# A change to a kernel

A Trainium2 kernel in raw Bass. Each change is traced through the code before it is run; then its result is given, and at the end why.

## The inputs

From the reference program:

~~~python
kernel_name = 'mk_gnn_resnorm_d4_gnn_r32_6e6a53'
~~~

The reference program's inputs, by name, type and shape:

~~~text
x: float32 [3125, 16]
src: int32 [103125]
dst: int32 [103125]
edge_attr_16: float32 [103125, 16]
edge_attr_8: float32 [103125, 8]
edge_type_230: int32 [103125]
edge_type_8: int32 [103125]
node_vec1: float32 [3125, 1]
L1_gnn_W1: float32 [8, 16, 32]
L1_gnn_root1: float32 [16, 32]
L1_gnn_b1: float32 [32]
L1_gnn_W2: float32 [8, 32, 16]
L1_gnn_root2: float32 [32, 16]
L1_gnn_b2: float32 [16]
L2_gnn_rel_weight: float32 [230, 16, 16]
L2_gnn_loop_weight: float32 [16, 16]
L2_gnn_rel_emb: float32 [230, 16]
L3_gnn_W_msg_tp: float32 [16, 8, 16]
L3_gnn_W_msg_lin: float32 [16, 16]
L3_gnn_W_upd_tp: float32 [16, 16, 16]
L3_gnn_W_upd_lin: float32 [16, 16]
~~~

## The kernel

This version passes the check below. Parts that the changes do not touch are left out, as marked.

~~~python
from contextlib import ExitStack
import concourse.bass as bass
from concourse import mybir
F32 = mybir.dt.float32
BF16 = mybir.dt.bfloat16
I32 = mybir.dt.int32
ALU = mybir.AluOpType
ACT = mybir.ActivationFunctionType
AX_X = mybir.AxisListType.X
RMAX = bass.bass_isa.ReduceOp.max
P = 128
N_NODES = 3125
N_EDGES = 103125
NW = -(-N_NODES // P)
T = -(-N_EDGES // P)
G = 13
NG = T // G
assert T % G == 0 and NG % 2 == 0
ON_CHIP = {"l1a": 4}
FEED = 3
MAX_ON = max(ON_CHIP.values())
RUN = 3
RUNS = -(-G // RUN)
D = 16
# ... lines 25 to 27 left out
A8 = 8
BANK = 512
# ... lines 30 to 33 left out
F = D + 1
# ... lines 35 to 49 left out
CH = (TAB + D) // 8
# ... lines 51 to 62 left out
NHALF = 2 * NG
SUB_MAX = 7
# ... lines 65 to 73 left out
def build(nc, x, dst, src, src_flat, dst_flat, first_flat, tile_first, attr16, attr8, rel230, rel8, w1, root1, b1, w2,
          root2, b2, relw, loopw, relemb, wz, lin_diag, upd_diag, ulin_diag, out):
    x_table = nc.dram_tensor("x_table", [P * NW, D], F32, kind="Internal").ap()
    y_table = nc.dram_tensor("y_table", [P * NW * R1, D], F32, kind="Internal").ap()
    t_table = nc.dram_tensor("t_table", [P * NW * R2, D], F32, kind="Internal").ap()
    z_nodes = nc.dram_tensor("z_nodes", [P * NW, D], F32, kind="Internal").ap()
    near_rows = nc.dram_tensor("near_rows", [P, T], BF16, kind="Internal").ap()
    window_rows = nc.dram_tensor("window_rows", [P, T], BF16, kind="Internal").ap()
# ... lines 82 to 84 left out
    with ctx:
        def sb(name, shape, dt=F32):
            return ctx.enter_context(nc.sbuf_tensor(name, shape, dt))
        def sem(name):
            return ctx.enter_context(nc.semaphore(name))
        edge_keys = sb("edge_keys", [P, 6 * T])
        rel_f, rel230_f, dst_key, dst_blk, dst_key0, dst_blk0 = [edge_keys[:, i * T:(i + 1) * T] for i in range(6)]
        first_off0 = sb("first_off0", [P, NG, RUNS], I32)
        select0 = sb("select0", [BN0, P + SHIFT0])
        inv_rel = sb("inv_rel", [P, NW, R1])
        inv_T = sb("inv_T", [NB_HALF, 2, P])
        src_lane = sb("src_lane", [P, T])
        src_win = sb("src_win", [P, T])
        src_row = sb("src_row", [P, T])
        src_blk8 = sb("src_blk8", [P, T])
        first_off_z = sb("first_off_z", [P, NG, RUNS], I32)
        count_c = sb("count_c", [P, BLK8], BF16)
        gather_row = sb("gather_row", [P, T], I32)
        first_off = sb("first_off", [P, NG, RUNS], I32)
        big = sb("big", [P, T * D])
        weights_big = sb("weights_big", [P, TAB + D])
# ... lines 106 to 112 stand in the diff
        sq_e = sb("sq_e", [P, G, D])
        msg = sb("msg", [P, 2, G, D + 1])
        col = {n: sb("e_" + n, [P, G]) for n in ("ss", "ssc", "z", "t", "rz", "u", "a", "q", "f")}
        count = sb("count", [P, 2 * P])
        select = sb("select", [P, R1 + 1, P + SHIFT])
        lane = sb("lane", [P, P])
        part = sb("part", [P, 1])
        ident = sb("ident", [P, P])
        zeros = sb("zeros", [P, BANK])
        flag = sb("flag", [P, 4])
        flag_i = sb("flag_i", [P, 1], I32)
        tick = sb("tick", [P, 1])
        part_i = sb("part_i", [P, 3], I32)
        part_f = sb("part_f", [P, 3 + R1])
        w1_sb = sb("w1_sb", [P, H1])
# ... lines 128 to 149 left out
        acc = ctx.enter_context(nc.psum_tensor("acc", [P, 7 * BANK], F32))
        misc = ctx.enter_context(nc.psum_tensor("misc", [P, BANK], F32))
# ... lines 152 to 168 left out
        attr8_sb = big[:, 0:T * A8].rearrange("p (t d) -> p t d", d=A8)
# ... lines 170 to 172 left out
        late = T * A8
# ... lines 174 to 176 left out
        product = big[:, late + 5200:late + 5200 + SUB_MAX * P]
# ... lines 178 to 183 left out
        tail = [edge_keys[:, s * 2240 + 1792:s * 2240 + 1792 + SUB_MAX * P // 2].bitcast(BF16) for s in range(2)]
        assert 2 * 2240 <= 6 * T
        ends = 0
# ... lines 187 to 193 left out
        hot_dst = [select[:, :, :].rearrange("p r e -> p (r e)")[:, s * G * P // 2:(s + 1) * G * P // 2].bitcast(BF16)
                   for s in range(2)]
        msg_pre = [rows[:, s, :, :].rearrange("p k d -> p (k d)")[:, 0:SUB_MAX * D] for s in range(2)]
        msg_l3 = [msg[:, s, :, :].rearrange("p k d -> p (k d)")[:, 0:SUB_MAX * D] for s in range(2)]
        hot8 = [hot_small[:, s * SUB_MAX * LO8:(s + 1) * SUB_MAX * LO8] for s in range(2)]
        own = T * A8
# ... lines 200 to 209 left out
        flat_i = hot_flat[:, 0:T].bitcast(I32)
        flat_b = hot_flat[:, T:T + T // 2].bitcast(BF16)
        own_flat = 2 * T
        dst_flat_i = hot_flat[:, own_flat:own_flat + T].bitcast(I32)
        first_flat_i = big[:, 0:T].bitcast(I32)
        near_b = rows[:, :, :, :].rearrange("p s k d -> p (s k d)")[:, 0:T // 2].bitcast(BF16)
        window_b = msg[:, :, :, :].rearrange("p s k d -> p (s k d)")[:, 0:T // 2].bitcast(BF16)
        near_row = [hot_flat[:, s * G * P:s * G * P + G * P // 2].bitcast(BF16) for s in range(2)]
        window_row = [hot_flat[:, s * G * P + G * P // 2:(s + 1) * G * P].bitcast(BF16) for s in range(2)]
        int_a = moving[:, 0, 0:T].bitcast(I32)
        int_b = moving[:, 0, T:2 * T].bitcast(I32)
        int_c = moving[:, 0, 2 * T:3 * T].bitcast(I32)
        int_d = moving[:, 0, 3 * T:4 * T].bitcast(I32)
        int_e = moving[:, 1, 0:T].bitcast(I32)
        int_t = moving[:, 1, T:2 * T].bitcast(I32)
        flt_w = moving[:, 1, 2 * T:3 * T]
        flt_t = moving[:, 1, 3 * T:4 * T]
        flt_u = moving[:, 1, T:2 * T]
        s_edges = sem("edges_loaded")
        s_attr16 = sem("attr16_loaded")
        s_weights = sem("weights_loaded")
        s_attr8 = sem("attr8_loaded")
        s_consts = sem("constants_ready")
        s_iota = sem("iotas_ready")
        s_violation = sem("violation_ready")
        s_allviol = sem("violation_reduced")
        s_flag = sem("flag_ready")
        s_dve = sem("vector_step")
        s_toact = sem("node_operand_ready")
# ... lines 239 to 252 stand in the diff
        s_used = {ph: sem(f"messages_used_{ph}") for ph in PH}
        s_wready = {ph: sem(f"wide_ready_{ph}") for ph in PH}
        s_wused = {ph: sem(f"wide_used_{ph}") for ph in PH}
        s_step = {ph: sem(f"message_step_{ph}") for ph in PH}
        s_summed = sem("sums_complete")
        s_sumread = sem("sums_read")
        s_norm = sem("squared_norms_ready")
        s_tanh = sem("tanh_ready")
        s_stat = sem("table_operand_ready")
        s_tabps = sem("table_product_ready")
        s_ev_a = sem("table_evacuated_by_scalar")
# ... lines 264 to 269 stand in the diff
        s_zrest = sem("z_rest_ready")
        s_zmid = sem("z_mid_ready")
        s_zlow = sem("z_low_ready")
        s_wz = sem("window_one_hot_ready")
        s_wzused = sem("window_one_hot_used")
        s_zg = sem("z_gathered")
        s_prod = sem("z_times_attr_ready")
        s_pre = sem("message_sum_ready")
        s_silu = sem("message_silu_ready")
        s_hot8 = sem("src_low_one_hot_ready")
        s_spread = sem("spread_message_ready")
        s_rest = sem("spread_rest_ready")
        s_tail = sem("spread_tail_ready")
        s_away = sem("src_block_distance_ready")
# ... lines 284 to 305 left out
        def pairs(eng, body, peel=2, tail=0):
            for g in range(peel):
                body(g, g % 2, g // 2)
            with eng.Fori(peel // 2, (NG - tail) // 2) as i:
                body(2 * i, 0, i)
                body(2 * i + 1, 1, i)
            for g in range(NG - tail, NG):
                body(g, g % 2, g // 2)
# ... lines 314 to 320 left out
        def later(g):
            return not isinstance(g, int) or g >= 2
        def not_first(g):
            return not isinstance(g, int) or g >= 1
        def has_next(g, n=1):
            return not isinstance(g, int) or g + n < NG
        def at(g):
            return bass.ds(g * G, G)
        COLUMNS = {"l1a": D, "l1b": D, "l2": F}
# ... lines 330 to 342 left out
        def _(sp):
            for to, frm in ((int_a, dst), (int_b, src), (int_c, rel8), (int_d, rel230),
                            (int_e, tile_first.partition_broadcast(P))):
                sp.dma_start(to, frm).then_inc(s_edges, 16)
# ... lines 347 to 351 left out
            for to, frm in ((w1_sb[:, :], w1), (root1_sb[0:D, :], root1), (root1_sb[D:D + 1, :], b1),
# ... lines 353 to 358 left out
                sp.dma_start(to, frm).then_inc(s_weights, 16)
# ... lines 360 to 362 left out
            sp.dma_start(window_rows, window_b).then_inc(s_lstored, 16)
            sp.wait_ge(s_lanes, 3)
            sp.dma_start(near_rows, near_b).then_inc(s_lstored, 16)
            sp.dma_start(big[:, :], attr16).then_inc(s_attr16, 16)
            sp.wait_ge(s_table, 1)
            sp.dma_start(x_table.rearrange("(p w) d -> p (w d)", p=P),
# ... lines 369 to 379 left out
            def load_lanes(ph):
                n = ON_CHIP[ph]
                flat = lane_rows.rearrange("(o p) t -> o (p t)", o=1).rearrange("o (g e) -> o g e", g=NG)
                def load(g, s, i):
                    if later(g):
                        sp.wait_ge(s_hotT[ph], g - 1)
                    frm = flat[:, bass.ds(g, 1), (G - n) * P:].rearrange("o g e -> o (g e)")
                    sp.dma_start(lane_row[s][:, 0:n * P], frm.partition_broadcast(P)).then_inc(s_lrow[ph][s], 16)
                pairs(sp, load)
            load_lanes("l1a")
            sp.wait_ge(s_table, 2)
            sp.dma_start(y_table.rearrange("(p w) d -> p (w d)", p=P), moving[:, 0, 0:WIDE]).then_inc(s_written, 16)
            t_rows = t_table.rearrange("(p w r) d -> p w (r d)", p=P, w=NW)
            def store(w, s, i):
                sp.wait_ge(s_ev_a, 4 * (w + 1))
                sp.wait_ge(s_ev_v, 4 * (w + 1))
                sp.dma_start(t_rows[:, bass.ds(w, 1), :], stage[s][:, None, :]).then_inc(s_tabst[s], 16)
            windows(sp, store)
            sp.wait_ge(s_tabst[0], 16 * (NW // 2 + 1))
            sp.wait_ge(s_tabst[1], 16 * (NW // 2))
            sp.dma_start(big[:, 0:T * A8], attr8).then_inc(s_attr8, 16)
            sp.wait_ge(s_table, 3)
            sp.dma_start(z_nodes.rearrange("(w p) d -> p w d", p=P), xc[:, :, :]).then_inc(s_written, 16)
# ... lines 403 to 415 stand in the diff
            sp.wait_ge(s_done, 16)
        @block.gpsimd
        def _(pool):
            nc.gpsimd.iota(count[:, :], [[1, 2 * P]], base=0, channel_multiplier=0,
                           allow_small_or_imprecise_dtypes=True)
            nc.gpsimd.iota(lane[:, :], [[1, P]], base=0, channel_multiplier=0, allow_small_or_imprecise_dtypes=True)
            nc.gpsimd.iota(part[:, :], [[0, 1]], base=0, channel_multiplier=1,
                           allow_small_or_imprecise_dtypes=True)
            nc.gpsimd.iota(count_c[:, :], [[1, BLK8]], base=-HALF8, channel_multiplier=0,
# ... lines 425 to 453 stand in the diff
                    pool.wait_ge(s_tabps, 8 * (w - 1))
                nc.gpsimd.tensor_copy(stat[:, s, :], tan_stack_T[:, bass.ds(w, 1), :].rearrange("p o e -> p (o e)")
                                      ).then_inc(s_stat, 1)
            windows(pool, operand)
# ... lines 458 to 470 stand in the diff
                if not isinstance(q, int) or q >= 2:
                    pool.wait_ge(s_used3, q - 1)
                nc.gpsimd.tensor_tensor(rest[h][:, 0:n * P], spread[h][:, 0:n * P], upper(spread[h])[:, 0:n * P],
                                        ALU.subtract).then_inc(s_rest, 1)
# ... lines 475 to 491 stand in the diff
            def function(out_, in_, func, scale=1.0):
                served[0] += 1
                act.wait_ge(s_toact, served[0])
                nc.scalar.activation(out_, in_, func, scale=scale).then_inc(s_fromact, 1)
            function(s_["g"][:, :], s_["f"][:, :], ACT.Sqrt)
            function(s_["d"][:, :], s_["c"][:, :], ACT.Sqrt)
            function(s_["d"][:, :], s_["c"][:, :], ACT.Sqrt)
            function(s_["c"][:, :], s_["b"][:, :], ACT.Sqrt, scale=C)
            function(s_["g"][:, :], s_["f"][:, :], ACT.Ln)
            def evacuate(w, s, i):
                if later(w):
                    act.wait_ge(s_tabst[s], 16 * i)
                for c in (0, 2, 4, 6):
                    act.wait_ge(s_tabps, 8 * w + c + 1)
# ... lines 506 to 514 left out
            pairs(act, hyperbolic)
# ... lines 516 to 523 left out
            def silu(q, h):
                n = (SUB[h][1] - SUB[h][0]) * D
                act.wait_ge(s_pre, q + 1)
                if not isinstance(q, int) or q >= 2:
                    act.wait_ge(s_spread, q - 1)
                nc.scalar.activation(msg_l3[h][:, 0:n], msg_pre[h][:, 0:n], ACT.Silu,
                                     scale=float((D * A8) ** -0.5)).then_inc(s_silu, 1)
            def distance(g):
                if not_first(g):
                    act.wait_ge(s_hoteven, g)
                for k in range(SUB_MAX):
                    last = nc.scalar.activation(away[:, k * BLK8:(k + 1) * BLK8], count_c[:, :], ACT.Abs, scale=-1.0,
                                                bias=src_blk8[:, bass.ds(g * G + k, 1)])
                last.then_inc(s_away, 1)
            def one_hot(g, s):
                act.wait_ge(s_away, g + 1)
                if later(g):
                    act.wait_ge(s_used3, 2 * g - 3)
                nc.scalar.activation(hot_even[s][:, :], away[:, :], ACT.Relu, bias=1.0, scale=-2.0).then_inc(s_hoteven, 1)
            distance(0)
            one_hot(0, 0)
            def last_layer(g, s, i):
                silu(2 * g, 0)
                if has_next(g):
                    distance(g + 1)
                silu(2 * g + 1, 1)
                if has_next(g):
                    one_hot(g + 1, 1 - s)
            pairs(act, last_layer, tail=2)
# ... lines 553 to 556 left out
        def _(dve):
# ... lines 558 to 570 left out
            def layer_norm(v):
                link(V.reduce_sum(s_["a"][:, :], v, AX_X))
# ... lines 573 to 575 left out
                link(V.reduce_sum(s_["b"][:, :], ncx[:, :, :], AX_X))
# ... lines 577 to 585 left out
            V.tensor_scalar(ident[:, :], lane[:, :], part[:, 0:1], None, ALU.is_equal).then_inc(s_topose, 1)
            dve.wait_ge(s_edges, 6 * 16)
            def bits(to, ids, op, n):
                link(V.tensor_scalar(int_t, ids, n, None, op))
                link(V.tensor_copy(to, int_t))
# ... lines 591 to 601 left out
            V.tensor_copy(gather_row[:, :], src_row[:, :]).then_inc(s_index, 1)
# ... lines 603 to 616 left out
            V.reduce_max(flag[:, 0:1], flt_u, AX_X).then_inc(s_violation, 1)
            dve.wait_ge(s_allviol, 1)
            link(V.tensor_scalar(flag[:, 2:3], flag[:, 1:2], 0.0, None, ALU.is_equal))
# ... lines 620 to 622 left out
            def first_columns(to, bank_b, banks, f):
# ... lines 624 to 628 left out
                link(V.tensor_copy(to, flt_t.rearrange("p (g k) -> p g k", k=G)[:, :, 0:G:RUN]))
# ... lines 630 to 647 left out
            link(V.tensor_scalar(select0[:, :], count[0:BN0, 0:P + SHIFT0], part[0:BN0, 0:1], float(SHIFT0),
                                 ALU.subtract, ALU.is_equal))
            V.memset(tick[:, :], 0.0).then_inc(s_flag, 1)
            link(V.tensor_copy(part_i[:, 0:1], part[:, 0:1]))
# ... lines 652 to 655 left out
            link(V.tensor_scalar(part_f[:, 3:3 + R1], count[:, 0:R1], part_f[:, 1:2], None, ALU.is_equal))
            link(V.tensor_scalar(select[:, R1, :], count[:, 0:P + SHIFT], part_f[:, 2:3], None, ALU.is_equal))
# ... lines 658 to 661 left out
            def hot_of(to, n, keys):
                return V.tensor_tensor(to, count[:, None, 0:n].to_broadcast([P, G, n]),
                                       keys[:, :, None].to_broadcast([P, G, n]), ALU.is_equal)
            NORM_STEPS = 11
            def norms(s, g, base):
                v = rows[:, s, :, :]
                n = [0]
                def step(ins):
                    n[0] += 1
                    ins.then_inc(s_step["l2"], 1)
                    dve.wait_ge(s_step["l2"], base + n[0])
                step(V.tensor_tensor(sq_e[:, :, :], v, v, ALU.mult))
                step(V.reduce_sum(col["ss"][:, :], sq_e[:, :, :], AX_X))
# ... lines 675 to 686 left out
            def lanes_hot(ph, g, s, i):
                n = ON_CHIP[ph]
                dve.wait_ge(s_lrow[ph][s], 16 * (i + 1))
                if later(g):
                    dve.wait_ge(s_allw[ph], n * (g - 1))
                V.tensor_scalar(hot_T[s][:, 0:n * P], lane_row[s][:, 0:n * P], part[:, 0:1], None, ALU.is_equal
                                ).then_inc(s_hotT[ph], 1)
                if not_first(g):
                    dve.wait_ge(s_kept[ph], n * g)
                V.tensor_tensor(hot_window[:, 0:n, :], count[:, None, 0:NW].to_broadcast([P, n, NW]),
                                src_win[:, bass.ds(g * G + G - n, n)][:, :, None].to_broadcast([P, n, NW]), ALU.is_equal
                                ).then_inc(s_hotw[ph], 1)
            def keep(ph, g, s, k):
# ... lines 700 to 703 left out
                if not isinstance(g, int) or n * g + k >= 2:
# ... lines 705 to 709 left out
            def own_row(ph, g, s, k):
                n = ON_CHIP[ph]
                dve.wait_ge(s_kept[ph], n * g + k + 1)
                V.reduce_sum(rows[:, s, G - n + k, :], all_windows[(n * s + k) % 2].rearrange("p (w d) -> p d w", d=D),
                             AX_X).then_inc(s_row[ph], 1)
# ... lines 715 to 722 left out
            def near_first():
                blocks = hot_small[:, 0:G * 2].rearrange("p (k b) -> p k b", k=G)
                def group(g, s, i):
                    if not_first(g):
                        dve.wait_ge(s_ready["l0"], g)
                    if later(g):
                        dve.wait_ge(s_used["l0"], g - 1)
                    hot_of(blocks, 2, dst_blk0[:, at(g)])
                    hot_of(rel_hot, R1, rel_f[:, at(g)]).then_inc(s_step["l0"], 1)
                    hot_of(hot_lane[:, s, :, 0:BN0], BN0, dst_key0[:, at(g)])
                    dve.wait_ge(s_step["l0"], g + 1)
                    for c0, c1, val in ((0, D, attr16_sb[:, at(g), :]), (D, F0, rel_hot)):
                        last = V.tensor_tensor(near0(s)[:, :, :, c0:c1],
                                               blocks[:, :, :, None].to_broadcast([P, G, 2, c1 - c0]),
                                               val[:, :, None, :].to_broadcast([P, G, 2, c1 - c0]), ALU.mult)
                    last.then_inc(s_ready["l0"], 1)
                pairs(dve, group)
            def wide_first():
                hot = hot_wide[:, 0:NB0]
                def group(g, s, i):
                    if not_first(g):
                        dve.wait_ge(s_ready["l0"], g)
                    if later(g):
                        dve.wait_ge(s_wused["l0"], G * (g - 1))
                    hot_of(hot_lane[:, s, :, 0:BN0], BN0, dst_key0[:, at(g)])
                    hot_of(rel_hot, R1, rel_f[:, at(g)])
                    for k in range(G):
                        tile = G * g + k
                        one = bass.ds(tile, 1)
                        if k:
                            dve.wait_ge(s_wready["l0"], tile)
                        if not isinstance(g, int) or tile >= 2:
                            dve.wait_ge(s_wused["l0"], tile - 1)
                        mv = wide0((s * G + k) % 2)
                        V.tensor_tensor(hot, count[:, 0:NB0], dst_blk0[:, one].to_broadcast([P, NB0]),
                                        ALU.is_equal).then_inc(s_step["l0"], 1)
                        dve.wait_ge(s_step["l0"], G * g + k + 1)
                        for c0, c1, val in ((0, D, attr16_sb[:, one, :]), (D, F0, rel_hot[:, k:k + 1, :])):
                            last = V.tensor_tensor(mv[:, :, c0:c1], hot[:, :, None].to_broadcast([P, NB0, c1 - c0]),
                                                   val.to_broadcast([P, NB0, c1 - c0]), ALU.mult)
                        last.then_inc(s_wready["l0"], 1)
                    dve.wait_ge(s_wready["l0"], G * (g + 1))
                    V.memset(tick[:, :], 0.0).then_inc(s_ready["l0"], 1)
                pairs(dve, group)
            def near_messages(ph):
                before = NORM_STEPS if ph == "l2" else 0
                on = ON_CHIP.get(ph, 0)
                def group(g, s, i):
                    if not_first(g):
                        dve.wait_ge(s_ready[ph], g)
                    if on and has_next(g):
                        keep(ph, g + 1, 1 - s, 0)
                    if later(g):
                        dve.wait_ge(s_used[ph], g - 1)
                    dve.wait_ge(s_landed[ph][s], 16 * (G - on) * (i + 1))
                    if on:
                        dve.wait_ge(s_row[ph], on * (g + 1))
                    val = rows[:, s, :, :]
                    if ph == "l2":
                        norms(s, g, (before + 1) * g)
                        val = msg[:, s, :, :]
                    mv = near(s)
                    f = val.shape[2]
                    blocks = hot_small[:, 0:G * 2].rearrange("p (k b) -> p k b", k=G)
                    hot_of(blocks, 2, dst_blk[:, at(g)]).then_inc(s_step[ph], 1)
                    dve.wait_ge(s_step[ph], (before + 1) * (g + 1))
                    V.tensor_tensor(mv[:, :, :, 0:f], blocks[:, :, :, None].to_broadcast([P, G, 2, f]),
                                    val[:, :, None, :].to_broadcast([P, G, 2, f]), ALU.mult)
                    hot_of(hot_lane[:, s, :, :], P, dst_key[:, at(g)]).then_inc(s_ready[ph], 1)
                    if on and has_next(g):
                        for k in range(1, on):
                            keep(ph, g + 1, 1 - s, k)
                            own_row(ph, g + 1, 1 - s, k - 1)
                        own_row(ph, g + 1, 1 - s, on - 1)
                        if has_next(g, 2):
                            lanes_hot(ph, g + 2, s, i + 1)
# ... lines 799 to 802 left out
                pairs(dve, group, tail=2 if on else 0)
            def wide_messages(ph):
                before = NORM_STEPS if ph == "l2" else 0
                hot = hot_wide[:, :]
                on = ON_CHIP.get(ph, 0)
                def group(g, s, i):
                    if not_first(g):
                        dve.wait_ge(s_ready[ph], g)
                    if later(g):
                        dve.wait_ge(s_wused[ph], G * (g - 1))
                    if on:
                        own_rows(ph, g, s)
                        if has_next(g):
                            lanes_hot(ph, g + 1, 1 - s, i + s)
                        dve.wait_ge(s_row[ph], on * (g + 1))
                    dve.wait_ge(s_landed[ph][s], 16 * (G - on) * (i + 1))
                    if ph == "l2":
                        norms(s, g, (before + G) * g)
                    hot_of(hot_lane[:, s, :, :], P, dst_key[:, at(g)])
                    for k in range(G):
                        tile = G * g + k
                        one = bass.ds(tile, 1)
                        val = msg[:, s, k:k + 1, :] if ph == "l2" else rows[:, s, k:k + 1, :]
                        f = val.shape[2]
                        if k:
                            dve.wait_ge(s_wready[ph], tile)
                        if not isinstance(g, int) or tile >= 2:
                            dve.wait_ge(s_wused[ph], tile - 1)
                        mv = wide((s * G + k) % 2)
                        V.tensor_tensor(hot, count[:, 0:NB], dst_blk[:, one].to_broadcast([P, NB]),
                                        ALU.is_equal).then_inc(s_step[ph], 1)
                        dve.wait_ge(s_step[ph], (before + G) * g + before + k + 1)
                        V.tensor_tensor(mv[:, :, 0:f], hot[:, :, None].to_broadcast([P, NB, f]),
                                        val.to_broadcast([P, NB, f]), ALU.mult).then_inc(s_wready[ph], 1)
                    dve.wait_ge(s_wready[ph], G * (g + 1))
                    V.memset(tick[:, :], 0.0).then_inc(s_ready[ph], 1)
                if on:
                    lanes_hot(ph, 0, 0, 0)
                pairs(dve, group, tail=2 if on else 0)
# ... lines 842 to 876 left out
            link(V.reduce_sum(deg[:, :], counts, AX_X))
# ... lines 878 to 899 left out
            messages("l1a")
            V.scalar_tensor_tensor(gather_row[:, :], src_row[:, :], float(R1), rel_f[:, :], ALU.mult, ALU.add
# ... lines 902 to 918 left out
            messages("l1b")
            V.scalar_tensor_tensor(gather_row[:, :], src_row[:, :], float(R2), rel230_f[:, :], ALU.mult, ALU.add
# ... lines 921 to 927 left out
            link(V.reduce_sum(s_["a"][:, :], na[:, :, :], AX_X))
# ... lines 929 to 954 left out
            def evacuate(w, s, i):
                if later(w):
# ... lines 957 to 961 left out
                V.tensor_copy(loopv[:, bass.ds(w, 1), :].rearrange("p o d -> p (o d)"), misc[:, LAST_TAB:CH])
# ... lines 963 to 966 left out
            link(V.reduce_sum(s_["a"][:, :], na[:, :, :], AX_X))
# ... lines 968 to 973 left out
            def rest_of_network(near_path):
                near_messages("l2") if near_path else wide_messages("l2")
# ... lines 976 to 982 left out
                link(V.reduce_sum(s_["a"][:, :], na[:, :, :], AX_X))
# ... lines 984 to 988 left out
                link(V.reduce_sum(s_["a"][:, :], na[:, :, :], AX_X))
                link(V.tensor_tensor(na[:, :, :], loopv[:, :, :], loopv[:, :, :], ALU.mult))
                link(V.reduce_sum(s_["b"][:, :], na[:, :, :], AX_X))
                link(V.tensor_tensor(na[:, :, :], loopv[:, :, :], nb[:, :, :], ALU.mult))
                link(V.reduce_sum(s_["c"][:, :], na[:, :, :], AX_X))
# ... lines 994 to 1005 left out
                layer_norm(nb[:, :, :])
                V.memset(tick[:, :], 0.0).then_inc(s_table, 1)
                dve.wait_ge(s_table, 3)
                to_tensor(V.memset(tick[:, :], 0.0))
                V.tensor_copy(nodeT[0:D, :, :].rearrange("p w e -> p (w e)"), acc[0:D, 0:NW * P]).then_inc(s_topose, 1)
                dve.wait_ge(s_attr8, 16)
                for r, (u0, u1) in enumerate(((0, ZROUND), (ZROUND, ZWIN))):
                    dve.wait_ge(s_zhigh, r + 1)
                    V.tensor_tensor(z_rest[:, u0 * P:u1 * P], acc[:, 0:(u1 - u0) * P], z_part[0][:, u0 * P:u1 * P],
                                    ALU.subtract).then_inc(s_zrest, 1)
                    dve.wait_ge(s_zmid, r + 1)
                    V.tensor_tensor(z_part[2][:, u0 * P:u1 * P], z_rest[:, u0 * P:u1 * P], z_part[1][:, u0 * P:u1 * P],
                                    ALU.subtract).then_inc(s_zlow, 1)
                dve.wait_ge(s_zlow, 2)
# ... lines 1020 to 1026 stand in the diff
                        V.scalar_tensor_tensor(hot_wz[w % 2][:, 0:(k1 - k0) * P], window_row[s][:, k0 * P:k1 * P], float(w),
                                               hot_dst[s][:, k0 * P:k1 * P], ALU.is_equal, ALU.mult).then_inc(s_wz, 1)
                def spread_out(q, h):
                    n = SUB[h][1] - SUB[h][0]
                    dve.wait_ge(s_hot8, q + 1)
                    dve.wait_ge(s_silu, q + 1)
                    if not isinstance(q, int) or q >= 2:
                        dve.wait_ge(s_used3, q - 1)
                    V.tensor_tensor(spread[h][:, 0:n * P].rearrange("p (k l d) -> p k l d", l=LO8, d=D),
                                    hot8[h][:, 0:n * LO8].rearrange("p (k l) -> p k l", l=LO8)[:, :, :, None
                                                                                               ].to_broadcast([P, n, LO8, D]),
# ... lines 1038 to 1043 stand in the diff
                    tiles = bass.ds(g * G + k0, n)
                    if not near_path:
                        window_hots(q, g, h, s, i)
                    if not isinstance(q, int) or q >= 1:
                        dve.wait_ge(s_pre, q)
                    dve.wait_ge(s_zg, q + 1)
                    V.tensor_tensor(product[:, 0:n * P].rearrange("p (k h j) -> p k h j", h=D, j=A8),
                                    zg_ps[h][:, 0:n * P].rearrange("p (k h j) -> p k h j", h=D, j=A8),
                                    attr8_sb[:, tiles, :][:, :, None, :].to_broadcast([P, n, D, A8]), ALU.mult
                                    ).then_inc(s_prod, 1)
                    if not isinstance(q, int) or q >= 2:
                        dve.wait_ge(s_spread, q - 1)
# ... lines 1056 to 1061 stand in the diff
                        for k in range(n):
# ... lines 1063 to 1078 stand in the diff
                link(V.tensor_scalar(agg_b, acc[0:PB, BANK:BANK + NBT * LD], lin, None, ALU.mult))
                link(V.tensor_copy(x_bT, acc[:, 2 * BANK:2 * BANK + NBT * PB]))
                for bt in range(NBT):
                    to_tensor(V.memset(tick[:, :], 0.0))
                    link(V.tensor_tensor(y_prod.rearrange("p (l k h) -> p l k h", l=LO8, k=D),
                                         y_ps.rearrange("p (l k h) -> p l k h", l=LO8, k=D),
                                         agg_b[:, bt * LD:(bt + 1) * LD].rearrange("p (l h) -> p l h", l=LO8)[:, :, None, :
                                                                        ].to_broadcast([PB, LO8, D, D]), ALU.mult))
                    link(V.reduce_sum(v_b[:, bt * LD:(bt + 1) * LD], y_prod.rearrange("p (c h) -> p c h", h=D), AX_X))
                to_act(V.memset(tick[:, :], 0.0))
                to_tensor(V.memset(tick[:, :], 0.0))
                to_tensor(V.tensor_copy(u_bT, acc[:, 0:NBT * PB]))
                link(V.tensor_scalar(agg_b, acc[0:PB, BANK:BANK + NBT * LD], lin, None, ALU.mult))
                x_flat = x_b[:, :, :].rearrange("p b c -> p (b c)")
                link(V.scalar_tensor_tensor(agg_b, x_flat, 2.0, agg_b, ALU.mult, ALU.add))
# ... lines 1094 to 1097 left out
                link(V.reduce_sum(col_b[0], by_node(agg_b), AX_X))
# ... lines 1099 to 1101 left out
                link(V.reduce_sum(col_b[1], by_node(u_b), AX_X))
# ... lines 1103 to 1112 left out
        def _(pe):
# ... lines 1114 to 1122 left out
            def add(to, lanes, mv):
                return M.matmul(to, lanes, mv, start=False, stop=False, skip_group_check=True)
# ... lines 1125 to 1127 left out
            def on_chip(ph, g, s, k):
# ... lines 1129 to 1131 left out
                if not isinstance(g, int) or n * g + k >= 1:
# ... lines 1133 to 1137 left out
            def scatter_first():
                def near_group(g, s, i):
                    loads[0] += 1
                    first = [pe.alloc_register(f"first_column_{loads[0]}_{k}") for k in range(RUNS)]
                    pe.load(first, first_off0[0:1, bass.ds(g, 1), :])
                    cols = [pe.snap(r, donate=True, min_val=0, max_val=BANKS_B0 * BANK - 2 * F0) for r in first]
                    pe.wait_ge(s_ready["l0"], g + 1)
                    for k in range(G):
                        last = add(acc[0:BN0, bass.ds(cols[k // RUN], 2 * F0)], hot_lane[:, s, k, 0:BN0],
# ... lines 1147 to 1157 left out
                with pe.If(narrow):
                    pairs(pe, near_group)
                with pe.Else():
                    pairs(pe, wide_group)
                close()
            def scatter(ph, near_path=None):
                f = COLUMNS[ph]
                on = ON_CHIP.get(ph, 0)
                def near_group(g, s, rows_of=None):
                    loads[0] += 1
                    first = [pe.alloc_register(f"first_column_{loads[0]}_{k}") for k in range(RUNS)]
                    pe.load(first, first_off[0:1, bass.ds(g, 1), :])
                    cols = [pe.snap(r, donate=True, min_val=0, max_val=7 * BANK - 2 * F) for r in first]
                    pe.wait_ge(s_ready[ph], g + 1)
                    for k in range(G):
                        to = acc[:, bass.ds(cols[k // RUN], 2 * F)].rearrange("p (b f) -> p b f", f=F)
                        last = add(to[:, :, 0:f], hot_lane[:, s, k, :], near(s)[:, k, :, 0:f])
# ... lines 1175 to 1177 left out
                def near_step(g, s, i):
                    if not on:
                        near_group(g, s)
                    elif isinstance(g, int) and g == 0:
                        for k in range(on):
                            on_chip(ph, 1, 1, k)
                    elif has_next(g):
# ... lines 1185 to 1189 left out
                def wide_group(g, s, i):
                    for k in range(on):
                        on_chip(ph, g, s, k)
                    for k in range(G):
                        pe.wait_ge(s_wready[ph], G * g + k + 1)
                        mv = wide((s * G + k) % 2)
                        for b in range(BANKS_B):
                            n = min(BANK_B, NB - b * BANK_B)
                            to = acc_bank[:, b, 0:n * F].rearrange("p (b f) -> p b f", f=F)
                            last = add(to[:, :, 0:f], hot_lane[:, s, k, :], mv[:, b * BANK_B:b * BANK_B + n, 0:f])
                        last.then_inc(s_wused[ph], 1)
                clear(BANKS_B)
                if near_path is not None:
                    pairs(pe, near_step if near_path else wide_group)
                    close()
                    return
                with pe.If(narrow):
                    for k in range(on):
                        on_chip(ph, 0, 0, k)
                    pairs(pe, near_step, tail=2 if on else 0)
                with pe.Else():
                    pairs(pe, wide_group)
                close()
            def to_nodes(to, of, r):
                for b in range(BW):
                    last = M.matmul(to, select[:, r, SHIFT - BN * b:SHIFT - BN * b + P],
                                    of[:, b:NB:BW, :], start=(b == 0), stop=(b == BW - 1))
# ... lines 1217 to 1226 left out
            for to, c0, c1 in ((misc[:, 0:NW * D], 0, D), (counts_ps, D, F0)):
                for b in range(BW0):
                    last = M.matmul(to, select0[:, SHIFT0 - BN0 * b:SHIFT0 - BN0 * b + P],
# ... lines 1230 to 1233 left out
            scatter("l1a")
# ... lines 1235 to 1261 left out
            scatter("l1b")
# ... lines 1263 to 1267 left out
            def table(w, s, i):
                pe.wait_ge(s_stat, w + 1)
                for c in range(8):
                    if not_first(w):
# ... lines 1272 to 1275 left out
                    to = misc[:, 0:CH] if c == 7 else acc[:, c * BANK:c * BANK + CH]
                    M.matmul(to, stat[:, s, :], w_high_mid[:, c * CH:(c + 1) * CH], start=True, stop=False)
                    M.matmul(to, stat[0:KX, s, :], w_low[:, c * CH:(c + 1) * CH], start=False, stop=True
                             ).then_inc(s_tabps, 1)
            windows(pe, table)
            pe.wait_ge(s_sumread, 2)
            def rest_of_network(near_path):
                scatter("l2", near_path)
# ... lines 1284 to 1300 left out
                def first_windows(g):
                    loads[0] += 1
                    first = [pe.alloc_register(f"first_column_{loads[0]}_{k}") for k in range(RUNS)]
                    pe.load(first, first_off_z[0:1, bass.ds(g, 1), :])
                    return [pe.snap(r, donate=True, min_val=0, max_val=(ZWIN - 1) * P) for r in first]
                def near_z(q, g, h, s, cols):
                    k0, k1 = SUB[h]
                    if h == 0:
                        pe.wait_ge(s_hotdst, g + 1)
                    if not_first(g):
                        pe.wait_ge(s_prod, q - 1)
                    for k in range(k0, k1):
                        for i in range(3):
                            last = M.matmul(zg_ps[h][:, (k - k0) * P:(k - k0 + 1) * P], hot_dst[s][:, k * P:(k + 1) * P],
                                            z_part[i][:, bass.ds(cols[k // RUN], P)], start=(i == 0), stop=(i == 2))
                    last.then_inc(s_zg, 1)
                def wide_z(q, g, h):
                    k0, k1 = SUB[h]
                    if not_first(g):
                        pe.wait_ge(s_prod, q - 1)
# ... lines 1321 to 1330 left out
                    M.matmul(tick_ps, zeros[:, 0:P], zeros[:, 0:1], start=True, stop=True).then_inc(s_zg, 1)
                def add_by_src(q, h, s, i):
# ... lines 1333 to 1336 left out
                    for k in range(k1 - k0):
                        for part_of in (upper(spread[h]), upper(rest[h]), tail[h]):
                            last = add(acc_src, part_of[:, k * P:(k + 1) * P], hot[:, k * BLK8:(k + 1) * BLK8])
                    last.then_inc(s_used3, 1)
                def last_layer(g, s, i):
                    cols = first_windows(g) if near_path else None
                    for h in range(2):
                        near_z(2 * g + h, g, h, s, cols) if near_path else wide_z(2 * g + h, g, h)
                        if not_first(g):
                            add_by_src(2 * g + h - 2, h, 1 - s, g - 1)
                pairs(pe, last_layer)
                add_by_src(NHALF - 2, 0, 1, NG - 1)
                add_by_src(NHALF - 1, 1, 1, NG - 1)
# ... lines 1350 to 1379 left out
def kernel(x, src, dst, edge_attr_16, edge_attr_8, edge_type_230, edge_type_8, node_vec1, L1_gnn_W1, L1_gnn_root1,
# ... lines 1381 to 1397 left out
    run_first = np.repeat(dst_e[0].reshape(NG, G)[:, ::RUN], RUN, axis=1)[:, :G].reshape(1, T)
# ... lines 1399 to 1433 left out
~~~

## The check

Each version is built for the chip and then run in the instruction-level simulator with its race detector on. The run must end, and the outputs must be finite and agree with the reference within bounds. A version can fail by a data race, a semaphore race, a deadlock, NaN or inf, wrong values, a read of memory that it has not written, or a refusal by the build. The simulator fills memory that was never written with NaN and refuses most reads of bytes that still belong to an earlier tile. The race detector takes semaphore waits and drains, with what follows from them, as order. Queue order serves between TensorE's matmuls and transposes, except in the row-tile case below; on another engine it does not order a compute instruction's write after an earlier compute instruction's read, whatever the distance. It also counts as data races, when nothing orders them, two engines on one PSUM bank and 32-partition quadrant, reads included; two matmuls from different row tiles of one tiling mode into one bank and quadrant; and two Pool instructions in which different Q7 cores both read or both write the same 16 partitions, the cores being counted from each operand's start partition. A wait on an engine's compute instruction covers its earlier compute instructions. Most reads of SBUF or PSUM bytes last written under another tensor's name are refused, padding included.

## Change 1, to the kernel above

~~~diff
--- before.py
+++ after.py
@@ -106,7 +106,6 @@
         moving = sb("moving", [P, 2, MOVE])
         hot_lane = sb("hot_lane", [P, 2, G, P])
         rows = sb("rows", [P, 2, G, D])
-        row_index = sb("row_index", [P, 2, G], I32)
         hot_small = sb("hot_small", [P, G * NW])
         hot_wide = sb("hot_wide", [P, NB])
         hot_window = sb("hot_window", [P, MAX_ON, NW])
@@ -239,14 +238,12 @@
         s_fromact = sem("node_function_ready")
         s_topose = sem("node_operand_for_tensor")
         s_posed = sem("node_product_ready")
-        s_seen = sem("row_index_seen")
         s_tangent = sem("tangent_transposed")
         s_wsplit = sem("weight_parts_ready")
         s_wstack = sem("weight_parts_stacked")
         s_table = sem("table_source_ready")
         s_written = sem("table_written")
         s_index = sem("gather_rows_ready")
-        s_staged = sem("row_index_staged")
         s_landed = {ph: [sem(f"rows_landed_{ph}_{s}") for s in range(2)] for ph in ("l1a", "l1b", "l2", "l3")}
         PH = ("l0", "l1a", "l1b", "l2", "l3")
         s_ready = {ph: sem(f"messages_ready_{ph}") for ph in PH}
@@ -264,6 +261,7 @@
         s_ev_v = sem("table_evacuated_by_vector")
         s_tabst = [sem(f"table_stored_{s}") for s in range(2)]
         s_nrow = [sem(f"dst_rows_loaded_{s}") for s in range(2)]
+        s_wrow = [sem(f"window_rows_loaded_{s}") for s in range(2)]
         s_hotdst = sem("dst_one_hot_ready")
         s_zps = sem("z_product_ready")
         s_zhigh = sem("z_high_ready")
@@ -403,13 +401,18 @@
             sp.wait_ge(s_written, 48)
             sp.dma_start(x_b[:, :, :], z_nodes.rearrange("(b p l) d -> p b (l d)", p=PB, l=LO8)).then_inc(s_xb, 16)
             sp.dma_start(upd_sb, upd_diag).then_inc(s_xb, 16)
+            near_of, window_of = [of.rearrange("(o p) t -> o (p t)", o=1).rearrange("o (g e) -> o g e", g=NG)
+                                  for of in (near_rows, window_rows)]
+            def group_of(of, g):
+                return of[:, bass.ds(g, 1), :].rearrange("o g e -> o (g e)").partition_broadcast(P)
             def load_rows(g, s, i):
                 if later(g):
+                    sp.wait_ge(s_hotdst, g - 1)
+                sp.dma_start(near_row[s], group_of(near_of, g)).then_inc(s_nrow[s], 16)
+                if later(g):
                     sp.wait_ge(s_zg, 2 * g - 2)
-                for to, of in ((near_row, near_rows), (window_row, window_rows)):
-                    frm = of.rearrange("(o p) t -> o (p t)", o=1).rearrange("o (g e) -> o g e", g=NG)
-                    frm = frm[:, bass.ds(g, 1), :].rearrange("o g e -> o (g e)")
-                    sp.dma_start(to[s], frm.partition_broadcast(P)).then_inc(s_nrow[s], 16)
+                    sp.wait_ge(s_wrow[s], 16 * i)
+                sp.dma_start(window_row[s], group_of(window_of, g)).then_inc(s_wrow[s], 16)
             pairs(sp, load_rows)
             sp.wait_ge(s_out, 1)
             sp.dma_start(out, out_b).then_inc(s_done, 16)
@@ -425,29 +428,27 @@
                            allow_small_or_imprecise_dtypes=True).then_inc(s_iota, 1)
             pool.wait_ge(s_violation, 1)
             nc.gpsimd.partition_all_reduce(flag[:, 1:2], flag[:, 0:1], P, RMAX).then_inc(s_allviol, 1)
-            def gather(n, ph, table):
+            def gather(ph, table):
                 tiles = G - ON_CHIP.get(ph, 0)
-                def group(g, s, i):
-                    if later(g):
+                for g in range(NG):
+                    s, i = g % 2, g // 2
+                    if g >= 2:
                         pool.wait_ge(s_ready[ph], g - 1)
                         pool.wait_ge(s_landed[ph][s], 16 * tiles * i)
-                    nc.gpsimd.tensor_copy(row_index[:, s, :], gather_row[:, at(g)]).then_inc(s_staged, 1)
-                    pool.wait_ge(s_staged, n * NG + g + 1)
-                    pool.sem_inc(s_seen, 1)
                     for k in range(tiles):
+                        t = g * G + k
                         nc.gpsimd.indirect_dma_start(
                             out=rows[:, s, k, :], out_offset=None, in_=table,
-                            in_offset=bass.IndirectOffsetOnAxis(ap=row_index[:, s, k:k + 1], axis=0),
+                            in_offset=bass.IndirectOffsetOnAxis(ap=gather_row[:, t:t + 1], axis=0),
                         ).then_inc(s_landed[ph][s], 16)
-                pairs(pool, group)
                 pool.wait_ge(s_landed[ph][0], 16 * tiles * NG // 2)
                 pool.wait_ge(s_landed[ph][1], 16 * tiles * NG // 2)
             pool.wait_ge(s_index, 1)
             pool.wait_ge(s_written, 16)
-            gather(0, "l1a", x_table)
+            gather("l1a", x_table)
             pool.wait_ge(s_index, 2)
             pool.wait_ge(s_written, 32)
-            gather(1, "l1b", y_table)
+            gather("l1b", y_table)
             pool.wait_ge(s_tangent, 1)
             def operand(w, s, i):
                 if later(w):
@@ -458,13 +459,8 @@
             pool.wait_ge(s_index, 3)
             pool.wait_ge(s_tabst[0], 16 * (NW // 2 + 1))
             pool.wait_ge(s_tabst[1], 16 * (NW // 2))
-            gather(2, "l2", t_table)
+            gather("l2", t_table)
             pool.wait_ge(s_table, 3)
-            def one_hot(g, s, i):
-                pool.wait_ge(s_nrow[s], 32 * (i + 1))
-                if later(g):
-                    pool.wait_ge(s_zg, 2 * g - 2)
-                nc.gpsimd.tensor_scalar(hot_dst[s], near_row[s], part[:, 0:1], None, ALU.is_equal).then_inc(s_hotdst, 1)
             def split(q, h):
                 n = SUB[h][1] - SUB[h][0]
                 pool.wait_ge(s_spread, q + 1)
@@ -475,17 +471,9 @@
                 pool.wait_ge(s_rest, q + 1)
                 nc.gpsimd.tensor_tensor(tail[h][:, 0:n * P], rest[h][:, 0:n * P], upper(rest[h])[:, 0:n * P],
                                         ALU.subtract).then_inc(s_tail, 1)
-            def last_layer(g, s, i):
-                if not_first(g):
-                    split(2 * g - 1, 1)
-                if isinstance(g, int) and g == 0:
-                    one_hot(0, 0, 0)
-                if has_next(g):
-                    one_hot(g + 1, 1 - s, i + s)
+            for g in range(NG):
                 split(2 * g, 0)
-            for g in range(NG):
-                last_layer(g, g % 2, g // 2)
-            split(NHALF - 1, 1)
+                split(2 * g + 1, 1)
         @block.scalar
         def _(act):
             served = [0]
@@ -1020,7 +1008,7 @@
                 def window_hots(q, g, h, s, i):
                     k0, k1 = SUB[h]
                     dve.wait_ge(s_hotdst, g + 1)
-                    dve.wait_ge(s_nrow[s], 32 * (i + 1))
+                    dve.wait_ge(s_wrow[s], 16 * (i + 1))
                     for w in range(NW):
                         if not isinstance(q, int) or NW * q + w >= 2:
                             dve.wait_ge(s_wzused, NW * q + w - 1)
@@ -1038,6 +1026,9 @@
                                     msg_l3[h][:, 0:n * D].rearrange("p (k d) -> p k d", d=D)[:, :, None, :
                                                                                              ].to_broadcast([P, n, LO8, D]),
                                     ALU.mult).then_inc(s_spread, 1)
+                def dst_hots(g, s, i):
+                    dve.wait_ge(s_nrow[s], 16 * (i + 1))
+                    V.tensor_scalar(hot_dst[s], near_row[s], part[:, 0:1], None, ALU.is_equal).then_inc(s_hotdst, 1)
                 def half(q, g, h, s, i):
                     k0, k1 = SUB[h]
                     n = k1 - k0
@@ -1056,6 +1047,11 @@
                     V.tensor_tensor(hot8[h][:, 0:n * LO8].rearrange("p (k l) -> p k l", l=LO8),
                                     count[:, None, 0:LO8].to_broadcast([P, n, LO8]),
                                     src_lane[:, tiles][:, :, None].to_broadcast([P, n, LO8]), ALU.is_equal).then_inc(s_hot8, 1)
+                    dve.wait_ge(s_prod, q + 1)
+                    V.reduce_sum(msg_pre[h][:, 0:n * D], product[:, 0:n * P].rearrange("p (c j) -> p c j", j=A8), AX_X
+                                 ).then_inc(s_pre, 1)
+                    if h == 0 and has_next(g):
+                        dst_hots(g + 1, 1 - s, i + s)
                     if h == 1:
                         if later(g):
                             dve.wait_ge(s_used3, 2 * g - 2)
@@ -1063,16 +1059,12 @@
                             last = V.tensor_scalar(hot_odd[s][:, k * BLK8:(k + 1) * BLK8], count_c[:, :],
                                                    src_blk8[:, bass.ds(g * G + k0 + k, 1)], None, ALU.is_equal)
                         last.then_inc(s_hotodd, 1)
-                    dve.wait_ge(s_prod, q + 1)
-                    V.reduce_sum(msg_pre[h][:, 0:n * D], product[:, 0:n * P].rearrange("p (c j) -> p c j", j=A8), AX_X
-                                 ).then_inc(s_pre, 1)
-                    if not isinstance(q, int) or q >= 1:
-                        spread_out(q - 1, 1 - h)
+                    spread_out(q, h)
                 def last_layer(g, s, i):
                     half(2 * g, g, 0, s, i)
                     half(2 * g + 1, g, 1, s, i)
-                pairs(dve, last_layer)
-                spread_out(NHALF - 1, 1)
+                dst_hots(0, 0, 0)
+                pairs(dve, last_layer, tail=2)
                 dve.wait_ge(s_summed, 5)
                 lin = float(D ** -0.5)
                 to_tensor(V.tensor_copy(sums_s, acc_src))
~~~

### Trace

1. Inventory, in diff order.
   - `row_index` (SBUF) is removed, as are semaphores `s_seen` and `s_staged`. `s_wrow[2]` is added.
   - SP `load_rows`: `near_row[s]` now counts on `s_nrow` (16 per group) and `window_row[s]` on `s_wrow`, with new waits on `s_hotdst` and `s_wrow`.
   - Pool `gather`: unrolled over 62 groups, with indices taken straight from `gather_row`.
   - Pool `one_hot` is removed, and the `split` loop is reordered.
   - DVE `window_hots`: waits on `s_wrow[s]`.
   - DVE `dst_hots`: new writer of `hot_dst`.
   - DVE `half`: the reduction moves before `hot_odd`, `dst_hots(g+1)` is inserted, and `spread_out(q, h)` runs in its own half instead of one half later. `pairs` gets `tail=2`.

2. Constants: T = ceil(103125/128) = 806, NG = 62, NHALF = 124. SBUF shrinks by one small tensor, so no space sum is needed.

3. Gather: do removed names leave users behind? The diff removes the printed declarations and uses, and no printed line still names them. The index operand `gather_row[:, t:t+1]` is I32 [P,1], like the old one; t runs from 0 to 805 at most (61*13+12), inside T.

4. Gather: can DVE overwrite `gather_row` while a gather still reads it? The next write follows `messages("l1a")`. In both paths each group does `dve.wait_ge(s_landed[ph][s], 16 * (G - on) * (i + 1))`. With on = 4 the last waits are 16*9*31 = 4464 on each semaphore, which is every gather of the phase. A landed gather has read its index, so the write is ordered. The read after the write is ordered by `s_index` 1, 2, 3.

5. Gather into `rows`: for g = 2, s = 0, i = 1 the waits are `s_ready` >= 1 and `s_landed[0]` >= 144. Group 0 has landed and been consumed. For g = 61, i = 30: `s_ready` >= 60 and 4320. This also makes each landed count unambiguous; the Trainium skill's DMA page warns that two DMAs in flight on one semaphore can fill each other's count. The old waits were the same, and `row_index` needed the staging pair only for itself.

6. SP `near_row[s]`: is it overwritten while DVE reads it? For g = 2, `s_hotdst` >= 1 means `dst_hots(0)` is done; for g = 61, >= 60 means `dst_hots(59)`. Since `dst_hots(g-2)` waited for its own load, write after write is also ordered. Its waits are `s_nrow[s]` >= 16(i+1): 16 for g = 0 and 496 for g = 61.

7. SP `window_row[s]`: the wait `s_zg` >= 2g-2 means both halves of g-2 are multiplied. In the wide path those products depend on `hot_wz`, built from the window row. In the near path no one consumes the row, and `s_wrow[s]` >= 16*i makes the previous fill land first. For g = 2: 16; for g = 60: 480. DVE's `16 * (i + 1)` cannot be met by a later fill, because that fill waits for `s_zg` of this group.

8. In the near path the last fills, g = 60 and 61, are waited on by nobody printed. Could a later write collide? The tail's buffers (`agg_b`, `y_prod`, `v_b`) are laid out in lines left out, so an overlap with `hot_flat` cannot be shown. It stays an uncertainty.

9. `dst_hots` operands: bf16 in SBUF, a [P,1] fp32 scalar and a bf16 output in SBUF, all starting at partition 0. This is legal on VectorE. `near_row` and `hot_dst` are views of the same tensors as before, so no new ownership arises.

10. `hot_dst[1-s]`: does `dst_hots(g+1)` overwrite a one-hot that TensorE still reads? Its last reader is `near_z(2g-1)`, which raises `s_zg` to 2g. In `half(2g)` DVE has already passed `dve.wait_ge(s_zg, q + 1)`, that is 2g+1. For g = 30: 61 against the needed 60. In the wide path the readers are DVE's own `window_hots` of g-1. DVE queue order would not suffice, but those products feed `s_wz`, then the multiplications, then `s_zg`. Of the wait lines of `wide_z` only the one on `s_prod` is printed; the one visible increment is of `s_zg`.

11. Indices of `dst_hots(g + 1, 1 - s, i + s)`: g = 0 gives (1,1,0), g = 1 gives (2,0,1), and symbolic 2i+1 gives (2i+2,0,i+1). `pairs` with `tail=2` loops over g = 2..59, then runs 60 and 61 as integers. `has_next(60)` issues group 61 and `has_next(61)` is false. Every group gets exactly one one-hot. `dst_hots(0)` sits inside `rest_of_network`, so whichever branch runs issues it once.

12. First `hot_dst[0]` write over `select`: `select` was read by TensorE. DVE has waited on `s_zlow`, after `s_zhigh` and the z products, which TensorE issues after the node sums. The skill's TensorE page says matmuls complete in program order, so those reads are finished.

13. Does running `spread_out(q, h)` at once make a cycle? Take q = 2g = 4. It needs `s_silu` 5; ACT's `silu(4)` needs `s_pre` 5, now raised just before, and `s_spread` 3, raised in half 2. Before it ACT runs `one_hot(2)`, needing `s_used3` 1, from TensorE group 1. It also needs `s_used3` 3, `add_by_src(2)`, which TensorE issues after `near_z(4)`, already complete. That add needs Pool's split 2, which needs `s_spread` 3. All precede.

14. Odd half q = 5: `hot_odd` waits `s_used3` 2; `spread_out(5)` waits 4, `add_by_src(3)`, issued after `near_z(5)`. ACT's `distance(3)` needs `s_hoteven` 3, from `one_hot(2)`, before `silu(5)`. `near_z(6)` needs `s_hotdst` 4, given by `dst_hots(3)` in half 4. SP for that load needs `s_hotdst` 2 and, for the preceding window, `s_zg` 2. No edge points forward. At the end, q = 122 and 123 spread inline, Pool splits them, and TensorE adds both after its loop.

15. Reuse of buffers under the new order: `product` is rewritten after `s_pre` >= q. `msg_pre[h]` is rewritten after `spread_out(q-2)`, which waited on the silu that read it. `hot8[h]` waits `s_spread` >= q-1. `spread[h]` waits `s_used3` >= q-1, and TensorE's add uses the rest and tail that Pool derived from it. `rest` and `tail` wait `s_used3` >= q-1 too. The pool instructions are full width with aligned start partitions, so each core stays on its own 16.

16. Weighing: the riskiest new access is DVE's write of `hot_dst[1-s]` in `half(2g)`, closed by `dve.wait_ge(s_zg, q + 1)`. The direct index reads close on `s_landed`. The remaining doubt is the unawaited final window fill against a tail layout that is not printed. The forecast is a pass.

Verdict before the run: it passes the check (chance of passing: 83 in 100).

### Result

The version failed with a semaphore race.

~~~text
SemaphoreRace: The program ends on core 0 but no engine of the core is ordered after these semaphore increments. Wait for each on core 0 before the program ends (a plain Pool drain also waits for Pool's own DMAs):
  semaphore $166 window_rows_loaded_1: SP (I-221) (incremented it to 496)
~~~

## Trying a fix

Step 8 found the fills that nobody awaits. The message's `window_rows_loaded_1` at 496 is `s_wrow[1]` after group 61, 16*31; SP's own last wait there is for 480. SP must wait for 496 on both semaphores after `pairs(sp, load_rows)`, since only the wide path waits in DVE.

~~~diff
--- before.py
+++ after.py
@@ -415,4 +415,6 @@
                 sp.dma_start(window_row[s], group_of(window_of, g)).then_inc(s_wrow[s], 16)
             pairs(sp, load_rows)
+            for s in range(2):
+                sp.wait_ge(s_wrow[s], 16 * NG // 2)
             sp.wait_ge(s_out, 1)
             sp.dma_start(out, out_b).then_inc(s_done, 16)
~~~

Each semaphore receives 31 fills of 16, so both reach exactly 496 on either path, and SP is then ordered after every fill before it waits on `s_out`. The waits depend only on DMAs already issued, so they add no cycle and no space. The remaining risk is a second fault behind the first one, such as a data race of the last fills with tail buffers in left-out lines. That is judged small. Chance of passing: 90 in 100.

The patched version passed the check.

The run bears out that slot 1's last window fill lacked a wait; the patched version was not run on a chip. The two waits cure the fault and keep the whole change. SP now holds the output DMA until both fills land. On the wide path DVE waits for them too. The message named slot 1 alone, so the need for slot 0's wait is not proven. A wait just before `sp.wait_ge(s_done, 16)` would also serve.

## Why change 1 failed

The deciding rule is the message's own: some engine of the core must be ordered after every DMA's semaphore increment before the program ends. Before the change both loads counted on `s_nrow`, and Pool's `pool.wait_ge(s_nrow[s], 32 * (i + 1))` covered them on either path. On a chip the effect is unclear: near-path code reads no window row, but the Trainium skill's DMA page says completion is not FIFO, so `s_done` does not prove that a fill landed.

The trace in hindsight. Step 8 stood on the fault: it said that the last fills "are waited on by nobody printed". It then asked only whether a later write could collide in SBUF. It never asked about the increment itself, though the check lists a semaphore race among the failures. Step 16 carried the point into a pass as a doubt about layout.

Step 7 reached the last value that SP waited for, but did not set it against the final count of the semaphore.

The printed code was enough. The removed `one_hot` held one wait that covered both loads, while the new `dst_hots` waits for `s_nrow` alone. The only consumer wait on `s_wrow` lies under `if not near_path:`. In the failing version SP's closing `sp.wait_ge(s_done, 16)` counts the output DMA alone.

To carry over. When a change splits one DMA semaphore in two, compare each new semaphore's final count with the largest wait on it, on every branch. A load that one branch never consumes still needs some engine ordered after its last increment before the program ends, by a wait for that count, by another wait that is known to follow it or, for Pool's own DMAs, by a plain Pool drain.
